# A change to a kernel

A Trainium2 kernel in raw Bass. Each change is traced through the code before it is run; then its result is given, and at the end why.

## The inputs

The reference program's inputs, by name, type and shape:

~~~text
x: float32 [128, 64, 1024]
cond_128: float32 [128, 128]
fside_S_0: float32 [64]
L0_cond_W0: float32 [128, 128]
L0_cond_b0: float32 [128]
L0_cond_W1: float32 [128, 128]
L0_cond_b1: float32 [128]
L0_cond_W2: float32 [128, 8]
L0_cond_b2: float32 [8]
L0_cond_weight: float32 [8, 64, 64, 1]
L0_cond_bias_k: float32 [8, 64]
L0_attn_w_qkv: float32 [1536, 1024]
L0_attn_b_qkv: float32 [1536]
L0_attn_w_o: float32 [1024, 512]
L0_attn_b_o: float32 [1024]
L0_cond2_weight: float32 [64, 16, 9]
L0_cond2_c_weight: float32 [64, 128]
L0_ffn_kernel: bool [1024, 1024]
L0_ffn_scale: float32 []
~~~

## The kernel

This version passes the check below. Parts that the changes do not touch are left out, as marked.

~~~python
from contextlib import ExitStack
import numpy as np
import concourse.bass as bass
from concourse import mybir
F32 = mybir.dt.float32
F32R = mybir.dt.float32r
U8 = mybir.dt.uint8
ALU = mybir.AluOpType
ACT = mybir.ActivationFunctionType
AX = mybir.AxisListType
P = 128
BATCH, SEQ, HID = 128, 64, 1024
PAIRS = BATCH // 2
HC = HID // P
HEADS, HEAD = 8, 64
PART = HEADS * HEAD
HP = HEADS // 2
QKV = 3 * PART
EXPERTS = 8
TAPS, PAD = 9, 4
GROUPS = 4
GC = SEQ // GROUPS
PH = P // GC
NJ = HID // PH
BG = 2 * GROUPS
BANK = 512
MASKED = -10000.0
def live(t):
    return not isinstance(t, int) or 0 <= t < PAIRS
def at(r, c, d):
    r2, c2 = r + (c + d) // 2, (c + d) % 2
    return 2 * r2 + c2, r2, c2
def run_steps(eng, step, first, loop_from, loop_to, last):
    for s in range(first, loop_from):
        step(s // 2, s % 2)
    with eng.Fori(loop_from // 2, loop_to // 2) as r:
        step(r, 0)
        step(r, 1)
    for s in range(loop_to, last + 1):
        step(s // 2, s % 2)
def build(nc, x, cond, fside, w0, b0, w1, b1, w2, b2, experts, bias_k,
          w_qkv, b_qkv, w_o, b_o, conv_w, ctx_w, ffn_k, ffn_scale, out):
    x_rows = x.rearrange("(t b) i h -> t (b i) h", b=2)
    out_rows = out.rearrange("(t b) i h -> t (b i) h", b=2)
    mix_d = nc.dram_tensor("mix_d", [BATCH, SEQ, SEQ], F32, kind="Internal").ap()
    aggb_d = nc.dram_tensor("aggb_d", [PAIRS, 1, 2 * SEQ], F32, kind="Internal").ap()
    convb_d = nc.dram_tensor("convb_d", [PAIRS, 1, 2 * SEQ], F32, kind="Internal").ap()
    vals_d = nc.dram_tensor("vals_d", [PAIRS, P, HP * P], F32, kind="Internal").ap()
    x1_d = nc.dram_tensor("x1_d", [PAIRS, P, HID], F32, kind="Internal").ap()
    with ExitStack() as whole:
        def sb(name, shape, dt=F32):
            return whole.enter_context(nc.sbuf_tensor(name, shape, dt))
        ident = sb("ident", [P, P])
        with ExitStack() as setup:
            setup_tiles = setup_tensors(nc, setup)
        late = Late()
        late.wo_rows = sb("wo_rows", [P, PH, PART])
        late.kernel_u8 = sb("kernel_u8", [P, PH, HID], U8)
        late.conv_rows = sb("conv_rows", [SEQ, GC, TAPS])
        late.bo = sb("bo_sb", [P, HID])
        late.scale = sb("scale_sb", [P, 1])
        late.conv_pad = sb("conv_pad", [SEQ, CK, GC])
        late.x1_res = sb("x1_res", [P, 2, PH, NJ])
        attend(nc, x_rows, cond, fside, w0, b0, w1, b1, w2, b2, experts, bias_k, ctx_w, w_qkv, b_qkv,
               w_o, b_o, conv_w, ffn_k, ffn_scale, ident, setup_tiles, late, mix_d, aggb_d, convb_d, vals_d)
        feed_forward(nc, x_rows, ident, late, convb_d, vals_d, x1_d, out_rows)
class Late:
    pass
class Setup:
    pass
CK = 24
FT = QKV // P
WB = 7
OWN = 2
MIX_SLOTS = 4
MIXES = SEQ * SEQ // BANK
def setup_tensors(nc, stack):
    def sb(name, shape, dt=F32):
        return stack.enter_context(nc.sbuf_tensor(name, shape, dt))
    s = Setup()
    s.tri = sb("tri", [P, P])
    s.cond = sb("cond_sb", [BATCH, P])
    s.w0 = sb("w0_sb", [P, P])
    s.w1 = sb("w1_sb", [P, P])
    s.w2 = sb("w2_sb", [P, EXPERTS])
    s.b0 = sb("b0_sb", [P, 1])
    s.b1 = sb("b1_sb", [P, 1])
    s.b2 = sb("b2_sb", [BATCH, EXPERTS])
    s.bias_k = sb("bk_sb", [EXPERTS, SEQ])
    s.ctx_w = sb("ctxw_sb", [SEQ, P])
    s.fside = sb("fside_sb", [BATCH, SEQ])
    s.experts = sb("exp_w", [EXPERTS, SEQ, SEQ])
    s.w_rows = sb("w_rows", [P, OWN, HID])
    s.cond_t = sb("cond_t", [P, BATCH])
    s.ctxw_t = sb("ctxw_t", [P, SEQ])
# ... lines 96 to 100 left out
    s.att_inv = sb("att_inv", [BATCH, 1])
    s.att_e = sb("att_e", [BATCH, EXPERTS])
    s.att = sb("att", [BATCH, EXPERTS])
    s.att_t = sb("att_t", [EXPERTS, BATCH])
    s.aggb = sb("aggb", [BATCH, SEQ])
    s.convb = sb("convb", [BATCH, SEQ])
    s.mix = sb("mix", [BATCH, MIX_SLOTS, BANK])
    return s
def attend(nc, x_rows, cond, fside, w0, b0, w1, b1, w2, b2, experts, bias_k, ctx_w, w_qkv, b_qkv,
           w_o, b_o, conv_w, ffn_k, ffn_scale, ident, st, late, mix_d, aggb_d, convb_d, vals_d):
    with ExitStack() as ctx:
        def sb(name, shape, dt=F32):
            return ctx.enter_context(nc.sbuf_tensor(name, shape, dt))
        def bank(name):
            return ctx.enter_context(nc.psum_tensor(name, [P, BANK], F32))
        def sem(name):
            return ctx.enter_context(nc.semaphore(name))
        w_hi = sb("w_hi", [P, HC, QKV], F32R)
# ... lines 119 to 125 left out
        y_sum = sb("y_sum", [P, HC, P])
        y_hi = sb("y_hi", [P, 2, HC, P], F32R)
        y_lo = sb("y_lo", [P, 2, HC, P], F32R)
        qk = sb("qk", [P, 2, PART])
        v_sb = sb("v_sb", [P, 2, PART])
# ... lines 131 to 137 left out
        probs_t = sb("probs_t", [P, HEADS, P])
        vals = sb("vals", [P, 2, HP, P])
        qkv_ps = [bank("qkv_ps0"), bank("qkv_ps1")]
# ... lines 141 to 144 left out
        bias_in, cleared = sem("bias_in"), sem("cleared")
# ... lines 146 to 154 left out
        FIRST, LOOP, ENDS, LAST = -1, 4, PAIRS - 2, PAIRS + 1
        cond_in, w0_in, w1_in, w2_in, biases_in, experts_in = (sem("cond_in"), sem("w0_in"), sem("w1_in"), sem("w2_in"),
                                                               sem("biases_in"), sem("experts_in"))
        rows_in = [sem(f"rows_in{n}") for n in range(WB)]
        zeroed, consts, masks = sem("zeroed"), sem("consts"), sem("masks")
        chain_pe, chain_act, chain_dve = sem("chain_pe"), sem("chain_act"), sem("chain_dve")
        mix_acc, mix_out = sem("mix_acc"), [sem("mix_out0"), sem("mix_out1")]
        mix_stored = [sem(f"mix_stored{n}") for n in range(MIX_SLOTS)]
        biases_stored, late_in = sem("biases_stored"), sem("late_in")
        wt_acc, wt_hi, wt_lo = sem("wt_acc"), sem("wt_hi"), sem("wt_lo")
        wt_ps = [score_ps[0], score_ps[1], turn_ps[0], turn_ps[1]]
        mix_ps = [y_ps[0], y_ps[1]]
        w_rows = [st.w_rows[:, 0, :], st.w_rows[:, 1, :], y_sum[:, :, :].rearrange("p a n -> p (a n)"),
                  probs_t[:, :, :].rearrange("p a n -> p (a n)"), qk[:, :, :].rearrange("p a n -> p (a n)"),
                  v_sb[:, :, :].rearrange("p a n -> p (a n)"), vals[:, :, :, :].rearrange("p s a n -> p (s a n)")]
        def mixes_at(k):
            return 2 * (k - 5) if 0 <= 2 * (k - 5) < MIXES else None
        def wt_out(w, n):
            f, half = n // 2, n % 2
            return w[:, 4 * half:4 * half + 4, f * P:(f + 1) * P]
        with nc.Block() as block:
            @block.sync
            def _(sp):
                for f in range(FT):
                    if f >= WB:
                        sp.wait_ge(wt_acc, 2 * (f - WB + 1))
                    sp.dma_start(w_rows[f % WB], w_qkv[f * P:(f + 1) * P, :]).then_inc(rows_in[f % WB], 16)
                    if f == 1:
                        sp.dma_start(st.experts[:, :, :], experts.rearrange("k o i a -> k o (i a)")).then_inc(experts_in, 16)
                def load_late():
                    sp.wait_ge(wt_acc, 2 * FT)
                    for dst, src in ((late.wo_rows[:, :, :], w_o.rearrange("(j p) n -> j p n", p=PH)),
                                     (late.kernel_u8[:, :, :], ffn_k.rearrange("(j p) f -> j p f", p=PH)),
                                     (late.conv_rows[:, :, :], conv_w),
                                     (late.scale[:, :], ffn_scale.to_broadcast([P, 1])),
                                     (late.bo[:, :], b_o.rearrange("(a n) -> a n", a=1).to_broadcast([P, HID]))):
                        sp.dma_start(dst, src).then_inc(late_in, 16)
                def load_x(t, r, c):
                    if live(t - 2):
                        sp.wait_ge(y_added, 2 * (t - 1))
                    sp.dma_start(x_sb[:, c, :], x_rows[t]).then_inc(inputs_in[c], 16)
                def load_mix(t, r, c):
                    for b in range(2):
                        half = slice(SEQ * b, SEQ * b + SEQ)
                        sp.dma_start(mix_sb[half, c, half], mix_pairs[t, half, :]).then_inc(inputs_in[c], 16)
                    sp.dma_start(aggb_sb[:, c, :], aggb_d[t].to_broadcast([P, P])).then_inc(inputs_in[c], 16)
                def store(t, r, c):
                    sp.wait_ge(vals_out, t + 1)
                    sp.dma_start(vals_d[t], vals[:, c, :, :].rearrange("p a n -> p (a n)")).then_inc(vals_stored[c], 16)
                def step(r, c):
                    if live(at(r, c, 2)[0]):
                        if not isinstance(r, int) or at(r, c, 0)[0] >= 0:
                            load_x(*at(r, c, 2))
                        load_mix(*at(r, c, 2))
                    if live(at(r, c, -2)[0]):
                        store(*at(r, c, -2))
                    if isinstance(r, int) and at(r, c, 0)[0] == 1:
                        load_late()
                mix_pairs = mix_d.rearrange("(t b) i o -> t (b i) o", b=2)
                load_x(0, 0, 0)
                load_x(1, 0, 1)
                for n in range(MIXES):
                    if n == 2:
                        sp.wait_ge(chain_dve, 9)
                        sp.dma_start(aggb_d.rearrange("t a (b o) -> (t a b) o", b=2), st.aggb[:, :]).then_inc(biases_stored, 16)
                        sp.dma_start(convb_d.rearrange("t a (b o) -> (t a b) o", b=2), st.convb[:, :]).then_inc(biases_stored, 16)
                    sp.wait_ge(mix_out[n % 2], n // 2 + 1)
                    sp.dma_start(mix_d.rearrange("b i o -> b (i o)")[:, n * BANK:(n + 1) * BANK],
                                 st.mix[:, n % MIX_SLOTS, :]).then_inc(mix_stored[n % MIX_SLOTS], 16)
                sp.wait_ge(cleared, 3)
                sp.wait_ge(biases_stored, 32)
                for n in range(MIX_SLOTS):
                    sp.wait_ge(mix_stored[n], 16 * (MIXES // MIX_SLOTS))
                load_mix(0, 0, 0)
                sp.dma_start(bias_sb[:, :], b_qkv.rearrange("(a n) -> a n", a=1).to_broadcast([P, QKV])).then_inc(bias_in, 16)
                run_steps(sp, step, FIRST, LOOP, ENDS, LAST)
                sp.wait_ge(late_in, 80)
                for c in range(2):
                    sp.wait_ge(vals_stored[c], 16 * (PAIRS // 2))
            @block.gpsimd
            def _(pool):
                nc.gpsimd.memset(ident[:, :], 0.0).then_inc(zeroed, 1)
                nc.gpsimd.memset(st.tri[:, :], 1.0).then_inc(zeroed, 1)
                pool.wait_ge(zeroed, 2)
                nc.gpsimd.affine_select(out=ident[:, :], in_=ident[:, :], compare_op=ALU.not_equal, fill=1.0,
                                        base=0, pattern=[[-1, P]], channel_multiplier=1).then_inc(consts, 1)
                nc.gpsimd.affine_select(out=st.tri[:, :], in_=st.tri[:, :], compare_op=ALU.is_ge, fill=0.0,
                                        base=0, pattern=[[-1, P]], channel_multiplier=1).then_inc(consts, 1)
                nc.gpsimd.memset(mix_sb[:, 0, :], 0.0).then_inc(cleared, 1)
                nc.gpsimd.memset(mix_sb[:, 1, :], 0.0).then_inc(cleared, 1)
                nc.gpsimd.memset(probs[:, :, :], 0.0).then_inc(cleared, 1)
                def add_masked(t, r, c):
                    pool.wait_ge(scores_cut, t + 1)
                    nc.gpsimd.tensor_tensor(scores[:, :, :], scores[:, :, :],
                                            masked[:, :].unsqueeze(1).to_broadcast([P, HEADS, SEQ]),
                                            ALU.add).then_inc(scores_masked, 1)
                def low_part(t, r, c):
                    for b in range(2):
                        chunks = slice(4 * b, 4 * b + 4)
                        pool.wait_ge(y_high, 2 * t + b + 1)
                        nc.gpsimd.tensor_tensor(y_lo[:, c, chunks, :], y_sum[:, chunks, :],
                                                y_hi[:, c, chunks, :].bitcast(F32), ALU.subtract).then_inc(y_low, 1)
                def step(r, c):
                    if live(at(r, c, -1)[0]):
                        add_masked(*at(r, c, -1))
                    if live(at(r, c, 1)[0]):
                        low_part(*at(r, c, 1))
                run_steps(pool, step, FIRST, LOOP, ENDS, LAST)
            @block.scalar
            def _(act):
                for dst, src, done in (
                        (st.cond[:, :], cond, cond_in),
                        (st.ctx_w[:, :], ctx_w, cond_in),
                        (st.w0[:, :], w0, w0_in),
                        (st.b0[:, :], b0.rearrange("(p a) -> p a", a=1), w0_in),
                        (st.w1[:, :], w1, w1_in),
                        (st.b1[:, :], b1.rearrange("(p a) -> p a", a=1), w1_in),
                        (st.w2[:, :], w2, w2_in),
                        (st.b2[:, :], b2.rearrange("(a k) -> a k", a=1).to_broadcast([BATCH, EXPERTS]), w2_in),
                        (st.bias_k[:, :], bias_k, biases_in),
                        (st.fside[:, :], fside.rearrange("(a k) -> a k", a=1).to_broadcast([BATCH, SEQ]), biases_in)):
                    act.dma_start(dst, src).then_inc(done, 16)
                def gate(k):
                    if k == 1:
                        act.wait_ge(chain_pe, 2)
                        nc.scalar.activation(st.h1[:, :], qkv_ps[1][:, 0:BATCH], ACT.Gelu,
                                             bias=st.b0[:, 0:1]).then_inc(chain_act, 1)
                    if k == 2:
                        act.wait_ge(chain_pe, 3)
                        nc.scalar.activation(st.h2[:, :], qkv_ps[0][:, 0:BATCH], ACT.Gelu,
                                             bias=st.b1[:, 0:1]).then_inc(chain_act, 1)
                    if k == 3:
                        act.wait_ge(chain_dve, 4)
                        nc.scalar.activation(st.att_e[:, :], st.logits[:, :], ACT.Exp, bias=st.neg_max[:, 0:1],
                                             accum_out=st.att_sum[:, 0:1]).then_inc(chain_act, 1)
                    if mixes_at(k) is not None:
                        n = mixes_at(k)
                        act.wait_ge(mix_acc, n + 1)
                        if n >= MIX_SLOTS:
                            act.wait_ge(mix_stored[n % MIX_SLOTS], 16 * (n // MIX_SLOTS))
                        nc.scalar.activation(st.mix[:, n % MIX_SLOTS, :], mix_ps[0][:, :], ACT.Copy).then_inc(mix_out[0], 1)
                for f in range(FT):
                    for n in (2 * f, 2 * f + 1):
                        act.wait_ge(wt_acc, n + 1)
                        nc.scalar.activation(wt_out(w_hi, n), wt_ps[n % 4][:, :].rearrange("p (q f) -> p q f", q=4),
                                             ACT.Copy).then_inc(wt_hi, 1)
                    gate(f)
                def values_out(t, r, c):
                    act.wait_ge(vals_acc, t + 1)
                    if live(t - 2):
                        act.wait_ge(vals_stored[c], 16 * r)
                    nc.scalar.activation(vals[:, c, :, :], turn_ps[0][:, :].rearrange("p (a n) -> p a n", a=HP),
                                         ACT.Copy).then_inc(vals_out, 1)
                def exponent(t, r, c):
                    act.wait_ge(shifted, t + 1)
                    if live(t - 1):
                        act.wait_ge(probs_ready, t)
                    nc.scalar.activation(exps[:, :, :], scores[:, :, :], ACT.Exp).then_inc(exped, 1)
                def high_part(t, r, c):
                    if live(t - 2):
                        act.wait_ge(qkv_acc, 3 * (t - 1))
                    for b in range(2):
                        chunks = slice(4 * b, 4 * b + 4)
                        act.wait_ge(y_added, 2 * t + b + 1)
                        nc.scalar.activation(y_hi[:, c, chunks, :], y_sum[:, chunks, :], ACT.Copy).then_inc(y_high, 1)
                def qk_turned_out(t, r, c):
                    if live(t - 1):
                        act.wait_ge(scores_acc, t)
                    for j in range(2):
                        act.wait_ge(turned, 2 * t + j + 1)
                        nc.scalar.activation(qk_t[:, j, :, :], turn_ps[j][:, :].rearrange("p (a n) -> p a n", a=HP),
                                             ACT.Copy).then_inc(qk_t_out, 1)
                def probs_turned_out(t, r, c):
                    if live(t - 1):
                        act.wait_ge(vals_acc, t)
                    for b in range(2):
                        act.wait_ge(probs_turned, 2 * t + b + 1)
                        nc.scalar.activation(probs_t[:, 4 * b:4 * b + 4, :],
                                             y_ps[b][:, :].rearrange("p (a n) -> p a n", a=4),
                                             ACT.Copy).then_inc(probs_t_out, 1)
                def step(r, c):
                    if live(at(r, c, -2)[0]):
                        values_out(*at(r, c, -2))
# ... lines 338 to 342 left out
                        qk_turned_out(*at(r, c, 0))
                    if live(at(r, c, -1)[0]):
                        probs_turned_out(*at(r, c, -1))
                run_steps(act, step, FIRST, LOOP, ENDS, LAST)
            @block.vector
            def _(dve):
                dve.wait_ge(consts, 2)
# ... lines 350 to 353 left out
                dve.wait_ge(masks, 1)
                nc.vector.tensor_scalar(masked[:, :], mask[:, :], -MASKED, MASKED, ALU.mult, ALU.add).then_inc(masks, 1)
                def gate(k):
                    if k == 0:
                        dve.wait_ge(chain_pe, 1)
                        nc.vector.tensor_copy(st.cond_t[:, :], qkv_ps[0][:, 0:BATCH]).then_inc(chain_dve, 1)
                        nc.vector.tensor_copy(st.ctxw_t[:, :], qkv_ps[0][:, P:P + SEQ]).then_inc(chain_dve, 1)
                    if k == 3:
                        dve.wait_ge(chain_pe, 4)
                        nc.vector.tensor_tensor(st.logits[:, :], qkv_ps[1][:, 0:EXPERTS], st.b2[:, :],
                                                ALU.add).then_inc(chain_dve, 1)
                        dve.wait_ge(chain_dve, 3)
                        nc.vector.tensor_reduce(st.neg_max[:, :], st.logits[:, :], AX.X, ALU.max,
                                                negate=True).then_inc(chain_dve, 1)
                        dve.wait_ge(chain_act, 3)
                        nc.vector.reciprocal(st.att_inv[:, :], st.att_sum[:, :]).then_inc(chain_dve, 1)
                        dve.wait_ge(chain_dve, 5)
                        nc.vector.tensor_scalar(st.att[:, :], st.att_e[:, :], st.att_inv[:, 0:1], None,
                                                ALU.mult).then_inc(chain_dve, 1)
                    if k == 4:
                        dve.wait_ge(chain_pe, 5)
                        nc.vector.tensor_copy(st.att_t[:, :], qkv_ps[0][0:EXPERTS, 0:BATCH]).then_inc(chain_dve, 1)
                    if k == 6:
                        dve.wait_ge(chain_pe, 7)
                        nc.vector.tensor_copy(st.aggb[:, :], qkv_ps[1][:, 0:SEQ]).then_inc(chain_dve, 1)
                        nc.vector.tensor_tensor(st.convb[:, :], qkv_ps[0][:, 0:SEQ], st.fside[:, :],
                                                ALU.add).then_inc(chain_dve, 1)
                    if mixes_at(k) is not None:
                        n = mixes_at(k) + 1
                        dve.wait_ge(mix_acc, n + 1)
                        if n >= MIX_SLOTS:
                            dve.wait_ge(mix_stored[n % MIX_SLOTS], 16 * (n // MIX_SLOTS))
                        nc.vector.tensor_copy(st.mix[:, n % MIX_SLOTS, :], mix_ps[1][:, :]).then_inc(mix_out[1], 1)
                for f in range(FT):
                    for n in (2 * f, 2 * f + 1):
                        dve.wait_ge(wt_hi, n + 1)
                        nc.vector.tensor_tensor(wt_out(w_lo, n), wt_ps[n % 4][:, :].rearrange("p (q f) -> p q f", q=4),
                                                wt_out(w_hi, n).bitcast(F32), ALU.subtract).then_inc(wt_lo, 1)
                    gate(f)
                dve.wait_ge(cleared, 3)
                def qkv_part_out(t, r, c, j):
                    if isinstance(t, int) and t == 0 and j == 0:
                        dve.wait_ge(bias_in, 16)
                    dve.wait_ge(qkv_acc, 3 * t + j + 1)
                    if j < 2:
                        if live(t - 1):
                            dve.wait_ge(turned, 2 * t + j - 1)
                        dst = qk[:, j, :]
                    else:
                        if live(t - 2):
                            dve.wait_ge(vals_acc, t - 1)
                        dst = v_sb[:, c, :]
                    nc.vector.tensor_tensor(dst, qkv_ps[(c + j) % 2][:, :], bias_sb[:, j * PART:(j + 1) * PART],
                                            ALU.add).then_inc(qkv_out, 1)
                def softmax(t, r, c):
# ... lines 409 to 417 left out
                    dve.wait_ge(scores_masked, t + 1)
                    nc.vector.tensor_reduce(row_max[:, :], scores[:, :, :], AX.X, ALU.max).then_inc(maxed, 1)
                    dve.wait_ge(maxed, t + 1)
                    nc.vector.tensor_tensor(scores[:, :, :], scores[:, :, :],
                                            row_max[:, :].unsqueeze(2).to_broadcast([P, HEADS, SEQ]),
                                            ALU.subtract).then_inc(shifted, 1)
                    dve.wait_ge(exped, t + 1)
                    nc.vector.tensor_reduce(row_sum[:, :], exps[:, :, :], AX.X, ALU.add).then_inc(summed, 1)
                    dve.wait_ge(summed, t + 1)
                    nc.vector.reciprocal(row_inv[:, :], row_sum[:, :]).then_inc(inverted, 1)
                def normalise(t, r, c):
                    dve.wait_ge(inverted, t + 1)
# ... lines 430 to 440 left out
                def add_bias(t, r, c):
                    for b in range(2):
                        chunks = slice(4 * b, 4 * b + 4)
                        dve.wait_ge(y_acc, 2 * t + b + 1)
                        if live(t - 1):
                            dve.wait_ge(y_low, 2 * t + b - 1)
                        nc.vector.tensor_tensor(y_sum[:, chunks, :], y_ps[b][:, :].rearrange("p (a n) -> p a n", a=4),
                                                aggb_sb[:, c, :].unsqueeze(1).to_broadcast([P, 4, P]),
                                                ALU.add).then_inc(y_added, 1)
                def step(r, c):
                    t = at(r, c, 0)[0]
                    if live(t):
# ... lines 453 to 459 left out
                        add_bias(*at(r, c, 1))
                    if live(t):
                        qkv_part_out(*at(r, c, 0), 2)
                run_steps(dve, step, FIRST, LOOP, ENDS, LAST)
            @block.tensor
            def _(pe):
                def gate(k):
                    if k == 0:
                        pe.wait_ge(cond_in, 32)
                        pe.transpose(qkv_ps[0][:, 0:BATCH], st.cond[:, :], ident[:, :])
                        pe.transpose(qkv_ps[0][:, P:P + SEQ], st.ctx_w[:, :], ident[0:SEQ, 0:SEQ]).then_inc(chain_pe, 1)
                    if k == 1:
                        pe.wait_ge(w0_in, 32)
                        pe.wait_ge(chain_dve, 2)
                        pe.matmul(qkv_ps[1][:, 0:BATCH], st.w0[:, :], st.cond_t[:, :], start=True, stop=True).then_inc(chain_pe, 1)
                    if k == 2:
                        pe.wait_ge(w1_in, 32)
                        pe.wait_ge(chain_act, 1)
                        pe.matmul(qkv_ps[0][:, 0:BATCH], st.w1[:, :], st.h1[:, :], start=True, stop=True).then_inc(chain_pe, 1)
                    if k == 3:
                        pe.wait_ge(w2_in, 32)
                        pe.wait_ge(chain_act, 2)
                        pe.matmul(qkv_ps[1][:, 0:EXPERTS], st.h2[:, :], st.w2[:, :], start=True, stop=True).then_inc(chain_pe, 1)
                    if k == 4:
                        pe.wait_ge(chain_dve, 6)
                        pe.transpose(qkv_ps[0][0:EXPERTS, 0:BATCH], st.att[:, :], ident[:, :]).then_inc(chain_pe, 1)
                    if k == 6:
                        pe.wait_ge(biases_in, 32)
                        pe.matmul(qkv_ps[1][:, 0:SEQ], st.att_t[:, :], st.bias_k[:, :], start=True, stop=True).then_inc(chain_pe, 1)
                        pe.matmul(qkv_ps[0][:, 0:SEQ], st.cond_t[:, :], st.ctxw_t[:, :], start=True, stop=True).then_inc(chain_pe, 1)
                    if mixes_at(k) is not None:
                        if k == 5:
                            pe.wait_ge(experts_in, 16)
                            pe.wait_ge(chain_dve, 7)
                        ins = BANK // SEQ
                        for n in (mixes_at(k), mixes_at(k) + 1):
                            if n >= 2:
                                pe.wait_ge(mix_out[n % 2], n // 2)
                            pe.matmul(mix_ps[n % 2][:, :], st.att_t[:, :],
                                      st.experts[:, :, n * ins:(n + 1) * ins].rearrange("k o i -> k i o"),
                                      start=True, stop=True).then_inc(mix_acc, 1)
                pe.wait_ge(consts, 1)
                for f in range(FT):
                    pe.wait_ge(rows_in[f % WB], 16 * (f // WB + 1))
                    for n in (2 * f, 2 * f + 1):
                        if n >= 4:
# ... lines 506 to 508 left out
                            last = pe.transpose(wt_ps[n % 4][:, q * P:(q + 1) * P],
                                                w_rows[f % WB][:, h * P:(h + 1) * P], ident[:, :])
                        last.then_inc(wt_acc, 1)
                    gate(f)
                for c in range(2):
                    pe.wait_ge(mix_out[c], MIXES // 2)
                def mix_x(t, r, c):
                    pe.wait_ge(inputs_in[c], 64 * (r + 1))
                    if live(t - 3):
                        pe.wait_ge(probs_t_out, 2 * (t - 2))
                    for h in range(HC):
                        last = pe.matmul(y_ps[h // 4][:, (h % 4) * P:(h % 4 + 1) * P], x_sb[:, c, h * P:(h + 1) * P],
                                         mix_sb[:, c, :], start=True, stop=True)
                        if h % 4 == 3:
                            last.then_inc(y_acc, 1)
                def qkv_part(t, r, c, j):
                    if isinstance(t, int) and t == 0:
                        pe.wait_ge(wt_lo, 2 * (j + 1) * PART // P)
                        pe.wait_ge(chain_dve, 9)
                    if j == 0:
                        pe.wait_ge(y_low, 2 * (t + 1))
                    if not isinstance(t, int) or 3 * t + j >= 2:
# ... lines 531 to 538 left out
                def turn_qk(t, r, c):
                    if live(t - 2):
                        pe.wait_ge(vals_out, t - 1)
                    for j in range(2):
                        pe.wait_ge(qkv_out, 3 * t + j + 1)
                        for a in range(HP):
                            last = pe.transpose(turn_ps[j][:, a * P:(a + 1) * P], qk[:, j, a * P:(a + 1) * P], ident[:, :])
                        last.then_inc(turned, 1)
# ... lines 547 to 559 left out
                def turn_probs(t, r, c):
                    pe.wait_ge(probs_ready, t + 1)
                    pe.wait_ge(y_added, min(2 * (t + 3), 2 * PAIRS) if isinstance(t, int) else 2 * (t + 3))
                    for head in range(HEADS):
                        last = pe.transpose(y_ps[head // 4][:, (head % 4) * P:(head % 4 + 1) * P], probs[:, head, :], ident[:, :])
                        if head % 4 == 3:
                            last.then_inc(probs_turned, 1)
                def values(t, r, c):
# ... lines 568 to 577 left out
                    last.then_inc(vals_acc, 1)
                def step(r, c):
                    t = at(r, c, 0)[0]
                    if live(t):
# ... lines 582 to 592 left out
                        turn_qk(*at(r, c, 0))
                    if live(at(r, c, -1)[0]):
                        turn_probs(*at(r, c, -1))
                run_steps(pe, step, FIRST, LOOP, ENDS, LAST)
def feed_forward(nc, x_rows, ident, late, convb_d, vals_d, x1_d, out_rows):
    with ExitStack() as ctx:
        def sb(name, shape, dt=F32):
            return ctx.enter_context(nc.sbuf_tensor(name, shape, dt))
        def bank(name):
            return ctx.enter_context(nc.psum_tensor(name, [P, BANK], F32))
        def sem(name):
            return ctx.enter_context(nc.semaphore(name))
# ... lines 605 to 616 left out
        vals = sb("vals_in", [P, 2, HP, P])
# ... lines 618 to 640 left out
        FIRST, LOOP, ENDS, LAST = -3, 2, PAIRS - 4, PAIRS - 1
# ... lines 642 to 689 left out
            def _(pool):
                nc.gpsimd.memset(late.conv_pad[:, :, :], 0.0).then_inc(pad_zero, 1)
                pool.wait_ge(pad_zero, 1)
                for c in range(2):
                    nc.gpsimd.memset(win[0:P // 2, c, :, 0:1], 0.0).then_inc(edges, 1)
                    pool.wait_ge(edges, 2 * c + 1)
                    nc.gpsimd.memset(win[P // 2:P, c, :, NJ:NJ + 1], 0.0).then_inc(edges, 1)
                    pool.wait_ge(edges, 2 * c + 2)
                for p in range(PH):
                    nc.gpsimd.tensor_scalar(signs[:, p, :], late.kernel_u8[:, p, :], 2.0, -1.0,
                                            ALU.mult, ALU.add).then_inc(signed, 1)
                def conv_low_part(t, r, c):
                    for b in range(2):
                        part = slice(4 * b, 4 * b + 4)
                        pool.wait_ge(conv_high, 2 * t + b + 1)
                        nc.gpsimd.tensor_tensor(conv_lo[:, c, :, part], conv[:, :, part],
                                                conv_hi[:, c, :, part].bitcast(F32), ALU.subtract).then_inc(conv_low, 1)
                def step(r, c):
                    if live(at(r, c, 1)[0]):
                        conv_low_part(*at(r, c, 1))
                run_steps(pool, step, FIRST, LOOP, ENDS, LAST)
            @block.scalar
            def _(act):
                for p in range(PH):
                    act.wait_ge(wo_turned, p + 1)
                    nc.scalar.activation(wo_hi[:, :, p * P:(p + 1) * P],
                                         wo_ps[p % 4][:, :].rearrange("p (a n) -> p a n", a=HP),
                                         ACT.Copy).then_inc(wo_high, 1)
                for d in range(2):
                    act.wait_ge(bands_turned, d + 1)
                    nc.scalar.activation(bands[:, d, :, :].rearrange("p g (q o) -> p q g o", q=PH),
                                         spare_ps[d][:, :].rearrange("p (q g o) -> p q g o", q=PH, g=GROUPS),
                                         ACT.Copy).then_inc(bands_out, 1)
                def conv_high_part(t, r, c):
                    if live(t - 2):
                        act.wait_ge(ffn_acc, 2 * (t - 1))
                    for b in range(2):
                        part = slice(4 * b, 4 * b + 4)
                        act.wait_ge(conv_added, 2 * t + b + 1)
                        nc.scalar.activation(conv_hi[:, c, :, part], conv[:, :, part], ACT.Copy).then_inc(conv_high, 1)
                def values_high_part(t, r, c):
                    act.wait_ge(attn_in[c], 32 * (r + 1))
                    if live(t - 2):
                        act.wait_ge(out_acc, 2 * (t - 1))
                    nc.scalar.activation(vals_hi[:, c], vals[:, c], ACT.Copy).then_inc(vals_high, 1)
                def step(r, c):
                    if live(at(r, c, 1)[0]):
                        conv_high_part(*at(r, c, 1))
                    if live(at(r, c, 3)[0]):
                        values_high_part(*at(r, c, 3))
                run_steps(act, step, FIRST, LOOP, ENDS, LAST)
# ... lines 741 to 855 left out
                def step(r, c):
                    if live(at(r, c, 2)[0]):
                        project(*at(r, c, 2))
                    if live(at(r, c, 1)[0]):
                        convolve(*at(r, c, 1))
                    if live(at(r, c, 0)[0]):
                        feed(*at(r, c, 0))
                run_steps(pe, step, FIRST, LOOP, ENDS, LAST)
_INS = ['x', 'cond_128', 'fside_S_0', 'L0_cond_W0', 'L0_cond_b0', 'L0_cond_W1', 'L0_cond_b1', 'L0_cond_W2',
        'L0_cond_b2', 'L0_cond_weight', 'L0_cond_bias_k', 'L0_attn_w_qkv', 'L0_attn_b_qkv', 'L0_attn_w_o',
        'L0_attn_b_o', 'L0_cond2_weight', 'L0_cond2_c_weight', 'L0_ffn_kernel', 'L0_ffn_scale']
def kernel(**inputs):
# ... lines 868 to 873 left out
    for name in _INS:
# ... lines 875 to 878 left out
        args.append(nc.dram_tensor(f"in_{name}_dram", a.shape, _mybir.dt.from_np(a.dtype), kind="ExternalInput").ap())
    args.append(nc.dram_tensor("out_0_dram", (BATCH, SEQ, HID), F32, kind="ExternalOutput").ap())
# ... lines 881 to 884 left out
~~~

## The check

Each version is built for the chip and then run in the instruction-level simulator with its race detector on. The run must end, and the outputs must be finite and agree with the reference within bounds. A version can fail by a data race, a semaphore race, a deadlock, NaN or inf, wrong values, a read of memory that it has not written, or a refusal by the build. The simulator fills memory that was never written with NaN and refuses most reads of bytes that still belong to an earlier tile.

## Change 1, to the kernel above

~~~diff
--- before.py
+++ after.py
@@ -4,6 +4,7 @@
 from concourse import mybir
 F32 = mybir.dt.float32
 F32R = mybir.dt.float32r
+BF16 = mybir.dt.bfloat16
 U8 = mybir.dt.uint8
 ALU = mybir.AluOpType
 ACT = mybir.ActivationFunctionType
@@ -42,6 +43,7 @@
           w_qkv, b_qkv, w_o, b_o, conv_w, ctx_w, ffn_k, ffn_scale, out):
     x_rows = x.rearrange("(t b) i h -> t (b i) h", b=2)
     out_rows = out.rearrange("(t b) i h -> t (b i) h", b=2)
+    exp_d = nc.dram_tensor("exp_d", [PARTS, P, SEQ * SEQ // OG], BF16, kind="Internal").ap()
     mix_d = nc.dram_tensor("mix_d", [BATCH, SEQ, SEQ], F32, kind="Internal").ap()
     aggb_d = nc.dram_tensor("aggb_d", [PAIRS, 1, 2 * SEQ], F32, kind="Internal").ap()
     convb_d = nc.dram_tensor("convb_d", [PAIRS, 1, 2 * SEQ], F32, kind="Internal").ap()
@@ -62,7 +64,7 @@
         late.conv_pad = sb("conv_pad", [SEQ, CK, GC])
         late.x1_res = sb("x1_res", [P, 2, PH, NJ])
         attend(nc, x_rows, cond, fside, w0, b0, w1, b1, w2, b2, experts, bias_k, ctx_w, w_qkv, b_qkv,
-               w_o, b_o, conv_w, ffn_k, ffn_scale, ident, setup_tiles, late, mix_d, aggb_d, convb_d, vals_d)
+               w_o, b_o, conv_w, ffn_k, ffn_scale, ident, setup_tiles, late, exp_d, mix_d, aggb_d, convb_d, vals_d)
         feed_forward(nc, x_rows, ident, late, convb_d, vals_d, x1_d, out_rows)
 class Late:
     pass
@@ -70,9 +72,13 @@
     pass
 CK = 24
 FT = QKV // P
-WB = 7
-OWN = 2
+WB = 8
+OWN = 3
 MIX_SLOTS = 4
+EARLY = 10
+PARTS = 3
+KS = PARTS * PARTS * EXPERTS
+OG = P // EXPERTS
 MIXES = SEQ * SEQ // BANK
 def setup_tensors(nc, stack):
     def sb(name, shape, dt=F32):
@@ -89,7 +95,10 @@
     s.bias_k = sb("bk_sb", [EXPERTS, SEQ])
     s.ctx_w = sb("ctxw_sb", [SEQ, P])
     s.fside = sb("fside_sb", [BATCH, SEQ])
-    s.experts = sb("exp_w", [EXPERTS, SEQ, SEQ])
+    s.experts = sb("exp_w", [P, SEQ * SEQ // OG])
+    s.exp_rest = sb("exp_rest", [P, SEQ * SEQ // OG])
+    s.exp_split = sb("exp_split", [P, PARTS, SEQ * SEQ // OG], BF16)
+    s.exp_parts = sb("exp_parts", [KS, SEQ, SEQ], BF16)
     s.w_rows = sb("w_rows", [P, OWN, HID])
     s.cond_t = sb("cond_t", [P, BATCH])
     s.ctxw_t = sb("ctxw_t", [P, SEQ])
@@ -101,13 +110,17 @@
     s.att_inv = sb("att_inv", [BATCH, 1])
     s.att_e = sb("att_e", [BATCH, EXPERTS])
     s.att = sb("att", [BATCH, EXPERTS])
+    s.att_split = sb("att_split", [BATCH, 2, EXPERTS], BF16)
+    s.att_rest = sb("att_rest", [BATCH, EXPERTS])
+    s.att_parts = sb("att_parts", [BATCH, PARTS, PARTS, EXPERTS])
     s.att_t = sb("att_t", [EXPERTS, BATCH])
+    s.att_parts_t = sb("att_parts_t", [KS, BATCH], BF16)
     s.aggb = sb("aggb", [BATCH, SEQ])
     s.convb = sb("convb", [BATCH, SEQ])
     s.mix = sb("mix", [BATCH, MIX_SLOTS, BANK])
     return s
 def attend(nc, x_rows, cond, fside, w0, b0, w1, b1, w2, b2, experts, bias_k, ctx_w, w_qkv, b_qkv,
-           w_o, b_o, conv_w, ffn_k, ffn_scale, ident, st, late, mix_d, aggb_d, convb_d, vals_d):
+           w_o, b_o, conv_w, ffn_k, ffn_scale, ident, st, late, exp_d, mix_d, aggb_d, convb_d, vals_d):
     with ExitStack() as ctx:
         def sb(name, shape, dt=F32):
             return ctx.enter_context(nc.sbuf_tensor(name, shape, dt))
@@ -155,6 +168,7 @@
         FIRST, LOOP, ENDS, LAST = -1, 4, PAIRS - 2, PAIRS + 1
         cond_in, w0_in, w1_in, w2_in, biases_in, experts_in = (sem("cond_in"), sem("w0_in"), sem("w1_in"), sem("w2_in"),
                                                                sem("biases_in"), sem("experts_in"))
+        experts_split, parts_stored, parts_in = sem("experts_split"), sem("parts_stored"), sem("parts_in")
         rows_in = [sem(f"rows_in{n}") for n in range(WB)]
         zeroed, consts, masks = sem("zeroed"), sem("consts"), sem("masks")
         chain_pe, chain_act, chain_dve = sem("chain_pe"), sem("chain_act"), sem("chain_dve")
@@ -164,9 +178,16 @@
         wt_acc, wt_hi, wt_lo = sem("wt_acc"), sem("wt_hi"), sem("wt_lo")
         wt_ps = [score_ps[0], score_ps[1], turn_ps[0], turn_ps[1]]
         mix_ps = [y_ps[0], y_ps[1]]
-        w_rows = [st.w_rows[:, 0, :], st.w_rows[:, 1, :], y_sum[:, :, :].rearrange("p a n -> p (a n)"),
-                  probs_t[:, :, :].rearrange("p a n -> p (a n)"), qk[:, :, :].rearrange("p a n -> p (a n)"),
-                  v_sb[:, :, :].rearrange("p a n -> p (a n)"), vals[:, :, :, :].rearrange("p s a n -> p (s a n)")]
+        w_rows = [st.w_rows[:, n, :] for n in range(OWN)] + [
+            probs_t[:, :, :].rearrange("p a n -> p (a n)"), qk[:, :, :].rearrange("p a n -> p (a n)"),
+            v_sb[:, :, :].rearrange("p a n -> p (a n)"), vals[:, :, :, :].rearrange("p s a n -> p (s a n)"),
+            y_sum[:, :, :].rearrange("p a n -> p (a n)")]
+        def run_setup(gate, tile, step):
+            for f in range(FT):
+                gate(f)
+                tile(f)
+                if f == EARLY:
+                    step(-1, 1)
         def mixes_at(k):
             return 2 * (k - 5) if 0 <= 2 * (k - 5) < MIXES else None
         def wt_out(w, n):
@@ -175,12 +196,24 @@
         with nc.Block() as block:
             @block.sync
             def _(sp):
+                small = {
+                    0: ((st.cond[:, :], cond, cond_in),
+                        (st.ctx_w[:, :], ctx_w, cond_in),
+                        (st.w0[:, :], w0, w0_in),
+                        (st.b0[:, :], b0.rearrange("(p a) -> p a", a=1), w0_in),
+                        (st.experts[:, :], experts.rearrange("k (g o) i a -> (k g) (o i a)", g=OG), experts_in)),
+                    1: ((st.w1[:, :], w1, w1_in),
+                        (st.b1[:, :], b1.rearrange("(p a) -> p a", a=1), w1_in)),
+                    2: ((st.w2[:, :], w2, w2_in),
+                        (st.b2[:, :], b2.rearrange("(a k) -> a k", a=1).to_broadcast([BATCH, EXPERTS]), w2_in)),
+                    3: ((st.bias_k[:, :], bias_k, biases_in),
+                        (st.fside[:, :], fside.rearrange("(a k) -> a k", a=1).to_broadcast([BATCH, SEQ]), biases_in))}
                 for f in range(FT):
+                    for dst, src, done in small.get(f, ()):
+                        sp.dma_start(dst, src).then_inc(done, 16)
                     if f >= WB:
                         sp.wait_ge(wt_acc, 2 * (f - WB + 1))
                     sp.dma_start(w_rows[f % WB], w_qkv[f * P:(f + 1) * P, :]).then_inc(rows_in[f % WB], 16)
-                    if f == 1:
-                        sp.dma_start(st.experts[:, :, :], experts.rearrange("k o i a -> k o (i a)")).then_inc(experts_in, 16)
                 def load_late():
                     sp.wait_ge(wt_acc, 2 * FT)
                     for dst, src in ((late.wo_rows[:, :, :], w_o.rearrange("(j p) n -> j p n", p=PH)),
@@ -215,7 +248,7 @@
                 load_x(1, 0, 1)
                 for n in range(MIXES):
                     if n == 2:
-                        sp.wait_ge(chain_dve, 9)
+                        sp.wait_ge(chain_dve, 16)
                         sp.dma_start(aggb_d.rearrange("t a (b o) -> (t a b) o", b=2), st.aggb[:, :]).then_inc(biases_stored, 16)
                         sp.dma_start(convb_d.rearrange("t a (b o) -> (t a b) o", b=2), st.convb[:, :]).then_inc(biases_stored, 16)
                     sp.wait_ge(mix_out[n % 2], n // 2 + 1)
@@ -243,6 +276,16 @@
                 nc.gpsimd.memset(mix_sb[:, 0, :], 0.0).then_inc(cleared, 1)
                 nc.gpsimd.memset(mix_sb[:, 1, :], 0.0).then_inc(cleared, 1)
                 nc.gpsimd.memset(probs[:, :, :], 0.0).then_inc(cleared, 1)
+                pool.wait_ge(experts_in, 16)
+                nc.gpsimd.tensor_copy(st.exp_split[:, 0, :], st.experts[:, :]).then_inc(experts_split, 1)
+                pool.wait_ge(experts_split, 1)
+                nc.gpsimd.tensor_tensor(st.exp_rest[:, :], st.experts[:, :], st.exp_split[:, 0, :],
+                                        ALU.subtract).then_inc(experts_split, 1)
+                pool.wait_ge(experts_split, 2)
+                nc.gpsimd.tensor_copy(st.exp_split[:, 1, :], st.exp_rest[:, :]).then_inc(experts_split, 1)
+                pool.wait_ge(experts_split, 3)
+                nc.gpsimd.tensor_tensor(st.exp_split[:, 2, :], st.exp_rest[:, :], st.exp_split[:, 1, :],
+                                        ALU.subtract).then_inc(experts_split, 1)
                 def add_masked(t, r, c):
                     pool.wait_ge(scores_cut, t + 1)
                     nc.gpsimd.tensor_tensor(scores[:, :, :], scores[:, :, :],
@@ -262,19 +305,16 @@
                 run_steps(pool, step, FIRST, LOOP, ENDS, LAST)
             @block.scalar
             def _(act):
-                for dst, src, done in (
-                        (st.cond[:, :], cond, cond_in),
-                        (st.ctx_w[:, :], ctx_w, cond_in),
-                        (st.w0[:, :], w0, w0_in),
-                        (st.b0[:, :], b0.rearrange("(p a) -> p a", a=1), w0_in),
-                        (st.w1[:, :], w1, w1_in),
-                        (st.b1[:, :], b1.rearrange("(p a) -> p a", a=1), w1_in),
-                        (st.w2[:, :], w2, w2_in),
-                        (st.b2[:, :], b2.rearrange("(a k) -> a k", a=1).to_broadcast([BATCH, EXPERTS]), w2_in),
-                        (st.bias_k[:, :], bias_k, biases_in),
-                        (st.fside[:, :], fside.rearrange("(a k) -> a k", a=1).to_broadcast([BATCH, SEQ]), biases_in)):
-                    act.dma_start(dst, src).then_inc(done, 16)
                 def gate(k):
+                    if k == 2:
+                        for part in range(PARTS):
+                            act.wait_ge(experts_split, (1, 3, 4)[part])
+                            act.dma_start(exp_d[part], st.exp_split[:, part, :]).then_inc(parts_stored, 16)
+                    if k == 4:
+                        act.wait_ge(parts_stored, 16 * PARTS)
+                        for part in range(PARTS):
+                            act.dma_start(st.exp_parts[part * KS // PARTS:(part + 1) * KS // PARTS, :, :].rearrange("k o i -> k (o i)"),
+                                          exp_d.rearrange("h (k g) x -> (h k) (g x)", g=OG)).then_inc(parts_in, 16)
                     if k == 1:
                         act.wait_ge(chain_pe, 2)
                         nc.scalar.activation(st.h1[:, :], qkv_ps[1][:, 0:BATCH], ACT.Gelu,
@@ -293,12 +333,11 @@
                         if n >= MIX_SLOTS:
                             act.wait_ge(mix_stored[n % MIX_SLOTS], 16 * (n // MIX_SLOTS))
                         nc.scalar.activation(st.mix[:, n % MIX_SLOTS, :], mix_ps[0][:, :], ACT.Copy).then_inc(mix_out[0], 1)
-                for f in range(FT):
+                def tile_high(f):
                     for n in (2 * f, 2 * f + 1):
                         act.wait_ge(wt_acc, n + 1)
                         nc.scalar.activation(wt_out(w_hi, n), wt_ps[n % 4][:, :].rearrange("p (q f) -> p q f", q=4),
                                              ACT.Copy).then_inc(wt_hi, 1)
-                    gate(f)
                 def values_out(t, r, c):
                     act.wait_ge(vals_acc, t + 1)
                     if live(t - 2):
@@ -343,7 +382,8 @@
                         qk_turned_out(*at(r, c, 0))
                     if live(at(r, c, -1)[0]):
                         probs_turned_out(*at(r, c, -1))
-                run_steps(act, step, FIRST, LOOP, ENDS, LAST)
+                run_setup(gate, tile_high, step)
+                run_steps(act, step, 0, LOOP, ENDS, LAST)
             @block.vector
             def _(dve):
                 dve.wait_ge(consts, 2)
@@ -370,9 +410,26 @@
                         dve.wait_ge(chain_dve, 5)
                         nc.vector.tensor_scalar(st.att[:, :], st.att_e[:, :], st.att_inv[:, 0:1], None,
                                                 ALU.mult).then_inc(chain_dve, 1)
+                        dve.wait_ge(chain_dve, 6)
+                        nc.vector.tensor_copy(st.att_split[:, 0, :], st.att[:, :]).then_inc(chain_dve, 1)
+                        dve.wait_ge(chain_dve, 7)
+                        nc.vector.tensor_tensor(st.att_rest[:, :], st.att[:, :], st.att_split[:, 0, :],
+                                                ALU.subtract).then_inc(chain_dve, 1)
+                        dve.wait_ge(chain_dve, 8)
+                        nc.vector.tensor_copy(st.att_split[:, 1, :], st.att_rest[:, :]).then_inc(chain_dve, 1)
+                        dve.wait_ge(chain_dve, 9)
+                        for part in range(2):
+                            nc.vector.tensor_copy(st.att_parts[:, part, :, :],
+                                                  st.att_split[:, part, :].unsqueeze(1).to_broadcast([BATCH, PARTS, EXPERTS])
+                                                  ).then_inc(chain_dve, 1)
+                        nc.vector.tensor_tensor(st.att_parts[:, 2, :, :],
+                                                st.att_rest[:, :].unsqueeze(1).to_broadcast([BATCH, PARTS, EXPERTS]),
+                                                st.att_split[:, 1, :].unsqueeze(1).to_broadcast([BATCH, PARTS, EXPERTS]),
+                                                ALU.subtract).then_inc(chain_dve, 1)
                     if k == 4:
                         dve.wait_ge(chain_pe, 5)
-                        nc.vector.tensor_copy(st.att_t[:, :], qkv_ps[0][0:EXPERTS, 0:BATCH]).then_inc(chain_dve, 1)
+                        nc.vector.tensor_copy(st.att_parts_t[:, :], qkv_ps[0][0:KS, 0:BATCH]).then_inc(chain_dve, 1)
+                        nc.vector.tensor_copy(st.att_t[:, :], qkv_ps[0][0:EXPERTS, P:P + BATCH]).then_inc(chain_dve, 1)
                     if k == 6:
                         dve.wait_ge(chain_pe, 7)
                         nc.vector.tensor_copy(st.aggb[:, :], qkv_ps[1][:, 0:SEQ]).then_inc(chain_dve, 1)
@@ -384,13 +441,11 @@
                         if n >= MIX_SLOTS:
                             dve.wait_ge(mix_stored[n % MIX_SLOTS], 16 * (n // MIX_SLOTS))
                         nc.vector.tensor_copy(st.mix[:, n % MIX_SLOTS, :], mix_ps[1][:, :]).then_inc(mix_out[1], 1)
-                for f in range(FT):
+                def tile_low(f):
                     for n in (2 * f, 2 * f + 1):
                         dve.wait_ge(wt_hi, n + 1)
                         nc.vector.tensor_tensor(wt_out(w_lo, n), wt_ps[n % 4][:, :].rearrange("p (q f) -> p q f", q=4),
                                                 wt_out(w_hi, n).bitcast(F32), ALU.subtract).then_inc(wt_lo, 1)
-                    gate(f)
-                dve.wait_ge(cleared, 3)
                 def qkv_part_out(t, r, c, j):
                     if isinstance(t, int) and t == 0 and j == 0:
                         dve.wait_ge(bias_in, 16)
@@ -460,7 +515,9 @@
                         add_bias(*at(r, c, 1))
                     if live(t):
                         qkv_part_out(*at(r, c, 0), 2)
-                run_steps(dve, step, FIRST, LOOP, ENDS, LAST)
+                run_setup(gate, tile_low, step)
+                dve.wait_ge(cleared, 3)
+                run_steps(dve, step, 0, LOOP, ENDS, LAST)
             @block.tensor
             def _(pe):
                 def gate(k):
@@ -481,25 +538,26 @@
                         pe.wait_ge(chain_act, 2)
                         pe.matmul(qkv_ps[1][:, 0:EXPERTS], st.h2[:, :], st.w2[:, :], start=True, stop=True).then_inc(chain_pe, 1)
                     if k == 4:
-                        pe.wait_ge(chain_dve, 6)
-                        pe.transpose(qkv_ps[0][0:EXPERTS, 0:BATCH], st.att[:, :], ident[:, :]).then_inc(chain_pe, 1)
+                        pe.wait_ge(chain_dve, 12)
+                        pe.transpose(qkv_ps[0][0:KS, 0:BATCH], st.att_parts[:, :, :].rearrange("b a e k -> b (a e k)"), ident[:, :])
+                        pe.transpose(qkv_ps[0][0:EXPERTS, P:P + BATCH], st.att[:, :], ident[:, :]).then_inc(chain_pe, 1)
                     if k == 6:
                         pe.wait_ge(biases_in, 32)
                         pe.matmul(qkv_ps[1][:, 0:SEQ], st.att_t[:, :], st.bias_k[:, :], start=True, stop=True).then_inc(chain_pe, 1)
                         pe.matmul(qkv_ps[0][:, 0:SEQ], st.cond_t[:, :], st.ctxw_t[:, :], start=True, stop=True).then_inc(chain_pe, 1)
                     if mixes_at(k) is not None:
                         if k == 5:
-                            pe.wait_ge(experts_in, 16)
-                            pe.wait_ge(chain_dve, 7)
+                            pe.wait_ge(parts_in, 16 * PARTS)
+                            pe.wait_ge(chain_dve, 14)
                         ins = BANK // SEQ
                         for n in (mixes_at(k), mixes_at(k) + 1):
                             if n >= 2:
                                 pe.wait_ge(mix_out[n % 2], n // 2)
-                            pe.matmul(mix_ps[n % 2][:, :], st.att_t[:, :],
-                                      st.experts[:, :, n * ins:(n + 1) * ins].rearrange("k o i -> k i o"),
+                            pe.matmul(mix_ps[n % 2][:, :], st.att_parts_t[:, :],
+                                      st.exp_parts[:, :, n * ins:(n + 1) * ins].rearrange("k o i -> k i o"),
                                       start=True, stop=True).then_inc(mix_acc, 1)
                 pe.wait_ge(consts, 1)
-                for f in range(FT):
+                def turn_tile(f):
                     pe.wait_ge(rows_in[f % WB], 16 * (f // WB + 1))
                     for n in (2 * f, 2 * f + 1):
                         if n >= 4:
@@ -509,10 +567,10 @@
                             last = pe.transpose(wt_ps[n % 4][:, q * P:(q + 1) * P],
                                                 w_rows[f % WB][:, h * P:(h + 1) * P], ident[:, :])
                         last.then_inc(wt_acc, 1)
-                    gate(f)
-                for c in range(2):
-                    pe.wait_ge(mix_out[c], MIXES // 2)
                 def mix_x(t, r, c):
+                    if isinstance(t, int) and t == 0:
+                        for b in range(2):
+                            pe.wait_ge(mix_out[b], MIXES // 2)
                     pe.wait_ge(inputs_in[c], 64 * (r + 1))
                     if live(t - 3):
                         pe.wait_ge(probs_t_out, 2 * (t - 2))
@@ -524,7 +582,7 @@
                 def qkv_part(t, r, c, j):
                     if isinstance(t, int) and t == 0:
                         pe.wait_ge(wt_lo, 2 * (j + 1) * PART // P)
-                        pe.wait_ge(chain_dve, 9)
+                        pe.wait_ge(chain_dve, 16)
                     if j == 0:
                         pe.wait_ge(y_low, 2 * (t + 1))
                     if not isinstance(t, int) or 3 * t + j >= 2:
@@ -593,7 +651,8 @@
                         turn_qk(*at(r, c, 0))
                     if live(at(r, c, -1)[0]):
                         turn_probs(*at(r, c, -1))
-                run_steps(pe, step, FIRST, LOOP, ENDS, LAST)
+                run_setup(gate, turn_tile, step)
+                run_steps(pe, step, 0, LOOP, ENDS, LAST)
 def feed_forward(nc, x_rows, ident, late, convb_d, vals_d, x1_d, out_rows):
     with ExitStack() as ctx:
         def sb(name, shape, dt=F32):
~~~

### Trace

1. The hunks, in order.
 - Constants: `BF16`; `WB` 7→8, `OWN` 2→3, `EARLY = 10`, `PARTS = 3`, `KS = 72`, `OG = 16`.
 - DRAM `exp_d` [3,128,256] bf16 is added and passed to `attend`.
 - Setup tiles: `experts` becomes [128,256]; `exp_rest`, `exp_split`, `exp_parts`, `att_split`, `att_rest`, `att_parts` and `att_parts_t` are new; `w_rows` gains a slot.
 - Semaphores `experts_split`, `parts_stored`, `parts_in`; the `w_rows` list is reordered with `y_sum` last; `run_setup` runs the gate before the tile and `step(-1, 1)` after tile 10.
 - SP takes over the small loads. Pool splits the experts. ACT does the DRAM round trip. DVE splits `att`. PE transposes 72 rows and multiplies in bf16.
 - `chain_dve` thresholds become 12, 14 and 16; the `mix_out` waits move into `mix_x`; `cleared` is awaited after `run_setup`.

2. Space and aliasing. `with ExitStack() as setup:` closes at once, so the setup tiles lie under `late`, and under `w_hi` if they are longer.
 Late: 16384 + 8192 + 576 + 4096 + 4 + 1536 + 8192 = 38980 bytes per partition.
 Setup before, taking the five omitted lines as h1, h2, logits, neg_max and att_sum (1064 bytes, a size inferred from their uses): 38836.
 Expert tiles go from 16384 to 1024 + 1024 + 1536 + 8192 = 11776, which is −4608. `w_rows` adds 4096. The att tiles add 32 + 32 + 288 + 256 = 608.
 New total: 38836 + 96 = 38932, which is 48 below 38980. By declared bytes the tail of `st.mix` stays clear of `w_hi`. Padding of the 4-byte tiles could consume the margin: with 32-byte slots setup is 39072 and late 39008. The printed code does not state the padding, so this remains a risk rather than a finding.

3. Expert layout. `"k (g o) i a -> (k g) (o i a)"` gives row k·16+g, holding four o values by 64 i values, 256 elements. The reload `"h (k g) x -> (h k) (g x)"` gives 24 rows of 4096, with g·256+x = o·64+i. This matches `exp_parts` [72, o, i]. The loop fills rows 0–23, 24–47 and 48–71 with the same 24 rows; no h index is missing, because the source is the whole of `exp_d`. `att_parts` [a, e, k] flattens to 24a+8e+k: att part a meets expert part e. All nine products are present, and three bf16 pieces keep nearly all of an fp32 mantissa.

4. Pool split. Increments: copy 1, residue 2, second copy 3, third part 4, with waits 1, 2, 3 between dependents. ACT awaits `(1, 3, 4)[part]`, the exact producers. Operands are in SBUF, which suits Pool. `st.experts` arrives under `experts_in` 16. Three stores yield `parts_stored` 48; the reload waits for all 48, as the Trainium skill's DMA ordering page asks for a read of bytes an earlier DMA wrote. PE awaits `parts_in` 48, so three unordered loads do no harm.

5. `chain_dve` count. Gate 0: 2. Gate 3: logits 3, max 4, reciprocal 5, att 6, split 7, rest 8, second split 9, parts 10, 11, 12. Gate 4: 13, 14. Gate 6: 15, 16. Each dependent DVE instruction waits on its producer's number; the three that fill `att_parts` write disjoint slices after 9. PE's 12 and 14, and the 16 on SP and in `qkv_part`, agree.

6. PSUM. At gate 4, do two transposes in `qkv_ps[0]` overlap or damage each other? One covers partitions 0–71 and columns 0–127, the other partitions 0–7 and columns 128–255. Nothing accumulates, and clearing bits leaves data. DVE waits for `chain_pe` 5, incremented by the second; the skill's TensorE page says matmuls complete in program order. The earlier reader of the bank, the gate 2 Gelu, is covered by `chain_act` 2. At gate 6 the new writes follow PE's wait for 14 at gate 5. Both fp32 reads sit on the bank alone. Closed.

7. Matmul operands. Stationary `att_parts_t` [72,128] bf16, moving [72, 8, 64] bf16, output 512 fp32, one bank. K is 72 on both sides and both start at partition 0. Mix n uses inputs 8n to 8n+7 for n = 0..7. Legal.

8. Gate order and deadlock. PE 0 → DVE 0 → PE 1 → ACT 1 → PE 2 → ACT 2 → PE 3 → DVE 3 ↔ ACT 3 (4 then `chain_act` 3) → PE 4. Each crossing needs only gates reached before the tile of the same index. ACT gate 2 also waits on Pool, which depends only on `experts_in` and its own memsets. SP's f = 11 needs `wt_acc` 8, tile 3, so SP reaches the mix stores. Gate 7 (n = 4, 5) needs stores of n = 0, 1; gate 8 (n = 6, 7) needs n = 2, 3, behind `chain_dve` 16 of gate 6. No cycle.

9. Early step. `at(-1, 1, 1)` is t = 0, c = 0, and `at(-1, 1, 0)` is t = −1, dead. PE runs `mix_x(0)` after both `mix_out` counts reach 4 and `inputs_in[0]` reaches 64 (16 + 32 + 16). SP supplies the last 48 of `inputs_in[0]` after gate 8's stores, without waiting for tile 11. Later `run_steps` begins at 0, so the step is not repeated. Pool and SP still run s = −1 themselves.

10. Does the early `add_bias` overwrite weight rows still being read? `y_sum` is slot 7, holding only f = 7; f = 15 does not exist. DVE awaits `y_acc`, from matmuls issued after PE's tile 10, hence after tile 7's transposes completed. Tile 11 uses slot 3, `probs_t`, whose refill awaits `wt_acc` 8; ACT writes it only after `probs_turned`, later than tile 11 on PE. Tile 11's banks are `score_ps` and `turn_ps`, while the early step uses `y_ps`. Closed.

11. Removed and moved waits. `cleared` 3 now follows DVE's early step. The early step reads `aggb_sb` and `y_ps`, ordered by `y_acc`; `mix_sb` is loaded by SP after its own `cleared` wait. `load_late` still waits for `wt_acc` 24, and SP has earlier awaited every mix store, which covers the last reads of the new setup tiles. `fside` and `b2` are read by DVE after `chain_pe` values that follow `biases_in` and `w2_in`. Parts of `step`, `qkv_part` and `setup_tensors` are left out; nothing is assumed beyond the stated sizes.

12. Weighing. Counts, layouts and aliases agree. The riskiest new access is the early write of `y_sum` over the row slot, closed by `dve.wait_ge(y_acc, 2 * t + b + 1)` behind tile 10. The remaining doubt is the 48-byte margin of step 2: if padding exceeds it, `st.mix` would spoil the first columns of `w_hi`. On the printed bytes, the forecast is a pass.

Verdict before the run: it passes the check (chance of passing: 70 in 100).

### Result

The version read memory that it had not written, or went out of bounds.

~~~text
RuntimeError: Attempt to read data for sbuf tensor w_hi (id: 48) accessed memory that's potentially conflicting with
  - mix (line 85, 
~~~

## Trying a fix

Step 2 found this. The message's `w_hi` (id 48) overlaps `mix`, last of the setup tiles (line 85 is their allocator; the text is cut there). With step 2's 32-byte slots, setup's 39072 bytes exceed late's 39008 by 64. Setup must shrink; `exp_rest` is needless, since `st.experts` can hold the residue.

~~~diff
--- before.py
+++ after.py
@@ -97,5 +97,4 @@
     s.fside = sb("fside_sb", [BATCH, SEQ])
     s.experts = sb("exp_w", [P, SEQ * SEQ // OG])
-    s.exp_rest = sb("exp_rest", [P, SEQ * SEQ // OG])
     s.exp_split = sb("exp_split", [P, PARTS, SEQ * SEQ // OG], BF16)
     s.exp_parts = sb("exp_parts", [KS, SEQ, SEQ], BF16)
@@ -280,10 +279,10 @@
                 nc.gpsimd.tensor_copy(st.exp_split[:, 0, :], st.experts[:, :]).then_inc(experts_split, 1)
                 pool.wait_ge(experts_split, 1)
-                nc.gpsimd.tensor_tensor(st.exp_rest[:, :], st.experts[:, :], st.exp_split[:, 0, :],
+                nc.gpsimd.tensor_tensor(st.experts[:, :], st.experts[:, :], st.exp_split[:, 0, :],
                                         ALU.subtract).then_inc(experts_split, 1)
                 pool.wait_ge(experts_split, 2)
-                nc.gpsimd.tensor_copy(st.exp_split[:, 1, :], st.exp_rest[:, :]).then_inc(experts_split, 1)
+                nc.gpsimd.tensor_copy(st.exp_split[:, 1, :], st.experts[:, :]).then_inc(experts_split, 1)
                 pool.wait_ge(experts_split, 3)
-                nc.gpsimd.tensor_tensor(st.exp_split[:, 2, :], st.exp_rest[:, :], st.exp_split[:, 1, :],
+                nc.gpsimd.tensor_tensor(st.exp_split[:, 2, :], st.experts[:, :], st.exp_split[:, 1, :],
                                         ALU.subtract).then_inc(experts_split, 1)
                 def add_masked(t, r, c):
~~~

Dropping `exp_rest` frees 1024 bytes, so padded setup is likely 38048 against late's 39008, and `mix` ends below `w_hi`. The subtraction reads and writes the same elements, as `add_masked` does; the wait for `experts_split` 1 covers the earlier copy, and nobody else reads `st.experts`. No count changes. The remaining risk is a second fault hidden by the first, in the early step or in left-out lines. Chance of passing: 88 in 100.

The patched version passed the check.

The patched version passes, which confirms that freeing setup space ends the overlap of `mix` and `w_hi`; it was not run on a chip. It does not confirm the byte totals, which rest on 1064 inferred bytes for left-out tiles. The patch cures the fault. It gives up only a separate residue tile; Pool's waits already put those four instructions in order.

## Why change 1 failed

The rule is one of lifetimes: `with ExitStack() as setup:` closes at once, so later tensors reuse the setup addresses, and `mix` must end before `w_hi` begins. Before the change the rounded totals, 38976 against 39008 with the inferred sizes, left 32 bytes free; only that room protected `w_hi`.

By the same inferred sizes and rounding the overlap after the change is 64 bytes, which are 16 fp32 columns of chunk 0. Tile 0 fills them. Gate 6 later writes `st.mix` slot 3 (n = 3), and gate 8 does so again (n = 7). The refused read is likely the first `qkv_part` matmul.

A chip with these addresses would also be harmed: mix values replace weights, giving wrong values (not run).

The trace in hindsight. Step 2 reached the place and even the arithmetic, then closed it with "this remains a risk rather than a finding", and step 12 forecast on "the printed bytes". It let the forecast rest on tensors packing by declared size.

The printed shapes argued for caution: setup has three printed tiles of last dimension 1 and two inferred ones, against one in late, while only 48 bytes were free. The earlier kernel fits under either way of counting, so its passing was no evidence against rounding.

Step 11's closing by mix stores covers the late loads only. `w_hi` is written from tile 0, before any mix store, and is read after the last one, so the two lifetimes overlap whatever the waits say. Step 12's "Counts, layouts and aliases agree" is therefore false as to aliases, and its "riskiest new access" was the wrong one: it was the tail of `st.mix`, not `y_sum`. Steps 3, 4 and 5 hold on recount. Step 10's conclusion holds too, but it names too many banks for tile 11: with `n` 22 and 23, `wt_ps[n % 4]` is `turn_ps[0]` and `turn_ps[1]` only, which are still apart from `y_ps`. The overlap that step 2 suspected is the only fault that the runs show, and the patched version does not have it.

To carry over. When a closed allocation scope is reused and a change brings its total within tens of bytes of the next live tensor, total both sides with each small tensor rounded up to the allocator's slot, and treat a result that flips under rounding as an open fault.
